# A change to a kernel

A Trainium2 kernel in Tile for eight cores. Each change is traced through the code before it is run; then its result is given, and at the end why.

## The inputs

From the reference program:

~~~python
kernel_name = 'mk_audio_tower_d1_tok_audfeat1024_r4_dab1db'
~~~

The reference program's inputs, by name, type and shape, before any split over the cores:

~~~text
x: bfloat16 [16, 128, 750]
L0_tok_W: bfloat16 [256, 128]
L0_tok_b: bfloat16 [256]
L0_attn_Wd: bfloat16 [2, 256, 64]
L0_attn_bd: bfloat16 [2, 64]
L0_attn_Wi: bfloat16 [2, 256, 64]
L0_attn_bi: bfloat16 [2, 64]
L0_attn_A_log: bfloat16 [2, 64]
L0_attn_Wo: bfloat16 [2, 64, 256]
L0_attn_bo: bfloat16 [2, 256]
L0_attn_Ws: bfloat16 [2, 64, 256]
L0_attn_bs: bfloat16 [2, 256]
L0_attn_gamma: bfloat16 [256]
L0_attn_beta: bfloat16 [256]
L0_ffn_router_w: bfloat16 [16, 256]
L0_ffn_correction_bias: bfloat16 [16]
L0_ffn_gate_w: bfloat16 [16, 256, 64]
L0_ffn_up_w: bfloat16 [16, 256, 64]
L0_ffn_down_w: bfloat16 [16, 64, 256]
L0_ffn_shared_gate_w: bfloat16 [512, 256]
L0_ffn_shared_up_w: bfloat16 [512, 256]
L0_ffn_shared_down_w: bfloat16 [256, 512]
~~~

## The kernel

This version passes the check below. Parts that the changes do not touch are left out, as marked.

~~~python
import numpy as np
import ml_dtypes
import concourse.tile as tile
from contextlib import ExitStack
from concourse import mybir
from concourse.replica_groups import get_cc_xor_peer_info
BF = mybir.dt.bfloat16
F32 = mybir.dt.float32
AF = mybir.ActivationFunctionType
ALU = mybir.AluOpType
AX = mybir.AxisListType
NT = 12
P = 125
T = 750
EPS = 1e-5
# ... lines 16 to 20 left out
def _ewma_consts():
    a = 0.9
    s = np.arange(T)[:, None]
    t = np.arange(T)[None, :]
    d = np.abs(t - s).astype(np.float64)
    wf = np.where(s == 0, 1.0, 0.1) * np.where(t >= s, a ** d, 0.0)
    wb = np.where(s == T - 1, 1.0, 0.1) * np.where(t <= s, a ** d, 0.0)
    K = 0.5 * (wf + wb)
    k0 = np.stack([K[P * i:P * i + P, P * i:P * i + P] for i in (0, 1, 5)], axis=1)
    V = np.zeros((P, 6, 12))
    C = np.zeros((12, T))
    p = np.arange(P)
    for m in range(6):
        vf = 0.05 * a ** (P - 1 - p)
# ... lines 35 to 41 left out
        for i in range(6):
            if i > m:
                C[m, P * i:P * i + P] = a ** (p + 1 + P * (i - m - 1))
            if i < m:
                C[6 + m, P * i:P * i + P] = a ** (P - p + P * (m - i - 1))
    return k0, V, C
def _blobs():
    k0, V, C = _ewma_consts()
    ident = np.eye(128)
    cen = (np.eye(256) - 1.0 / 256).reshape(2, 128, 256).transpose(1, 0, 2).reshape(128, 512)
    pad = lambda z: np.concatenate([z, np.zeros((128 - z.shape[0], z.shape[1]))], 0)
    ones = np.full((128, 64), 1.0 / 256)
    a = np.concatenate([pad(k0.reshape(P, 375)), pad(V.reshape(P, 72))], 1)
    sel = np.zeros((5, 256))
    sel[[0, 2, 4], 64] = 1.0
    sel[[0, 2, 4], 128 + 0] = 1.0
    b = np.concatenate([cen, ones, pad(sel)], 1)
# ... lines 59 to 62 left out
    return _bf(ident), _bf(a), _bf(C), _bf(b), r
def kernel(tc, ins, outs):
# ... lines 65 to 72 left out
    V, S, G, PE = nc.vector, nc.scalar, nc.gpsimd, nc.tensor
    EN = mybir.EngineType
    with ExitStack() as es:
        wp = es.enter_context(tc.sbuf_pool(name="w", bufs=1))
        wf = es.enter_context(tc.sbuf_pool(name="wf", bufs=4))
        pp = es.enter_context(tc.psum_pool(name="ps", bufs=8))
        es.enter_context(tc.manual_schedule(engines={EN.PE, EN.Activation, EN.DVE, EN.Pool, EN.SP}))
        wks = ExitStack()
        wk = wks.enter_context(tc.sbuf_pool(name="wk", bufs=2))
        def sb(shape, dt=BF, name=None):
            return wp.tile(shape, dt, name=name)
        def ps(shape=(128, 512), dt=F32):
            return pp.tile(list(shape), dt, tag="ps", name="ps")
        wt = sb([128, 512], name="wt")
        V.memset(wt[:], 0.0)
        xs = sb([128, 2, T], name="xs")
        ident_t = sb([128, 128], name="ident")
# ... lines 90 to 94 left out
        W = sb([128, 2, 128], name="W")
        nc.scalar.dma_start(out=W[:], in_=ins["L0_tok_W"].rearrange("(k p) c -> p k c", p=128))
        S.preload_act_table_set("natural_log_exp_and_others")
        B = sb([128, 832], name="B")
        nc.sync.dma_start(out=B[:], in_=dB[:, :])
        Cc = sb([12, T], name="Cc")
        nc.gpsimd.dma_start(out=Cc[:], in_=dC[:, :])
        R5 = sb([5, 256], name="R5")
        nc.gpsimd.dma_start(out=R5[0:1, :], in_=ins["L0_tok_b"][None, :])
        nc.gpsimd.dma_start(out=R5[1:3, :], in_=ins["L0_attn_bo"][:, :])
        nc.gpsimd.dma_start(out=R5[3:5, :], in_=ins["L0_attn_bs"][:, :])
        V6 = sb([6, 64], name="V6")
        nc.gpsimd.dma_start(out=V6[0:2, :], in_=ins["L0_attn_bd"][:, :])
        nc.gpsimd.dma_start(out=V6[2:4, :], in_=ins["L0_attn_bi"][:, :])
        nc.gpsimd.dma_start(out=V6[4:6, :], in_=ins["L0_attn_A_log"][:, :])
        Wdi = sb([128, 2, 2, 128], name="Wdi")
        nc.sync.dma_start(out=Wdi[:, :, :, 0:64].rearrange("p l k n -> p (l k) n"),
                          in_=ins["L0_attn_Wd"].rearrange("l (k p) n -> p (l k) n", p=128))
        nc.sync.dma_start(out=Wdi[:, :, :, 64:128].rearrange("p l k n -> p (l k) n"),
                          in_=ins["L0_attn_Wi"].rearrange("l (k p) n -> p (l k) n", p=128))
        WoS = sb([128, 2, 256], name="WoS")
        WsS = sb([128, 2, 256], name="WsS")
        for h in range(2):
            nc.sync.dma_start(out=WoS[64 * h:64 * h + 64], in_=ins["L0_attn_Wo"].rearrange("l n d -> n l d"))
            nc.sync.dma_start(out=WsS[64 * h:64 * h + 64], in_=ins["L0_attn_Ws"].rearrange("l n d -> n l d"))
        sg = sb([128, 4, 256], name="sg")
        su = sb([128, 4, 256], name="su")
        sd = sb([128, 2, 512], name="sd")
        nc.sync.dma_start(out=sg[:], in_=ins["L0_ffn_shared_gate_w"].rearrange("(k p) c -> p k c", p=128))
        nc.sync.dma_start(out=su[:], in_=ins["L0_ffn_shared_up_w"].rearrange("(k p) c -> p k c", p=128))
        rw = sb([16, 256], name="rw")
        nc.sync.dma_start(out=rw[:], in_=ins["L0_ffn_router_w"][:, :])
        Rc = sb([128, 16], F32, name="Rc")
        nc.sync.dma_start(out=Rc[:], in_=dR[:, :])
        cb16 = sb([128, 16], name="cb16")
        nc.sync.dma_start(out=cb16[:], in_=ins["L0_ffn_correction_bias"][None, :].broadcast_to([128, 16]))
        gwr = sb([128, 2, 16, 64], name="gwr")
        uwr = sb([128, 2, 16, 64], name="uwr")
        dwn = sb([128, 12, 256], name="dwn")
        for k in range(2):
            nc.sync.dma_start(out=gwr[:, k], in_=ins["L0_ffn_gate_w"][:, 128 * k:128 * k + 128, :].rearrange("e p h -> p e h"))
            nc.sync.dma_start(out=uwr[:, k], in_=ins["L0_ffn_up_w"][:, 128 * k:128 * k + 128, :].rearrange("e p h -> p e h"))
        nc.sync.dma_start(out=sd[:], in_=ins["L0_ffn_shared_down_w"].rearrange("(k p) c -> p k c", p=128))
        for m in range(8):
            nc.sync.dma_start(out=dwn[:, 4 + m, :], in_=ins["L0_ffn_down_w"][:, 8 * m:8 * m + 8, :])
        ident = ident_t[:]
        def k0(i):
            v = 0 if i == 0 else (2 if i == 5 else 1)
            return A[0:P, 125 * v:125 * v + 125]
        def vrow(i):
            return A[0:P, 375 + 12 * i:387 + 12 * i]
# ... lines 146 to 153 stand in the diff
        G.memset(BD[:], 0.0)
        ZZ = sb([128, 2, 256], name="ZZ")
        ZZc = sb([128, 4, 256], name="ZZc")
        for b in range(2):
            G.memset(ZZc[64 - 64 * b:128 - 64 * b, b, :], 0.0)
        stz = sb([128, 2, 128], name="stz")
        G.memset(stz[:], 0.0)
        G.memset(stz[64:128, 0, 64:65], 1.0)
        G.memset(stz[0:64, 1, 0:1], 1.0)
        V6d = sb([6, 2, 64], name="V6d")
# ... lines 164 to 173 stand in the diff
                PE.matmul(w[:], lhsT=wt[:, 0:128], rhs=wt[:], start=True, stop=True)
        warm(6)
        xT = sb([P, 2, 6, 128], name="xT")
        E = sb([128, 2, T], name="E")
        for b in range(2):
# ... lines 179 to 197 stand in the diff
            for q in range(3):
# ... lines 199 to 296 stand in the diff
            t = wk.tile([128, 375], F32, name="t")
            V.tensor_scalar(t[:], xd, bd, CAP, op0=ALU.add, op1=ALU.min)
            return t
        def soft_e(t):
            S.activation(t[:], t[:], AF.Exp)
            S.activation(t[:], t[:], AF.Ln, bias=1.0)
        def delta(xd, bd, t):
            dl = wk.tile([128, 375], F32, name="dl")
            V.scalar_tensor_tensor(dl[:], xd, bd, t[:], op0=ALU.add, op1=ALU.max)
            return dl
        def decay(l, dl):
            dc = wk.tile([128, 375], F32, name="dc")
            S.activation(dc[:], dl[:], AF.Exp, scale=nA[:, l:l + 1])
            return dc
        def drive(xu, bu, dl):
            dr = wk.tile([128, 375], F32, name="dr")
            V.scalar_tensor_tensor(dr[:], xu, bu, dl[:], op0=ALU.add, op1=ALU.mult)
            return dr
        def scan(hs, j, dc, dr):
            V.tensor_tensor_scan(hs[:, 375 * j:375 * j + 375], dc[:], dr[:],
                                 0.0 if j == 0 else hs[:, 374:375], op0=ALU.mult, op1=ALU.add)
        def pre0(j, u):
            pd = ps()
# ... lines 320 to 389 stand in the diff
            p1 = ps()
            for k in range(2):
                PE.matmul(p1[:, 0:128], lhsT=tr[:, k, :], rhs=Wdi[:, 1, k, :], start=(k == 0), stop=(k == 1))
            for k in range(2):
                PE.matmul(zmp[:, s:s + 1], lhsT=tr[:, 2 + k, :], rhs=ones[:, 0:1], start=(k == 0), stop=(k == 1))
# ... lines 395 to 519 stand in the diff
        WX = sb([128, 2, 256], name="WX")
        def residual_pieces():
# ... lines 522 to 527 stand in the diff
                yield
            p1 = ps()
            for k in range(2):
                PE.matmul(p1[:, 128 * k:128 * k + 128], lhsT=W[:, k, :], rhs=ident, start=True, stop=True)
            S.copy(WT[:], p1[:, 0:256])
            yield
            for k in range(2):
                pt = ps((128, 4, 128), BF)
                for m in range(4):
                    PE.transpose(pt[:, m, :], sd[:, k, 128 * m:128 * m + 128], ident)
                S.copy(dwn[:, 0:4, 128 * k:128 * k + 128], pt[:])
                yield
        N = NT
        lg = sb([P, N, 16], F32, name="lg")
        cb = sb([128, 16], F32, name="cb")
        cw = sb([P, N, 16, 8], name="cw")
# ... lines 544 to 556 stand in the diff
            pl = ps((P, N, 16))
            for g in range(N):
                for k in range(2):
                    PE.matmul(pl[:, g, :], lhsT=xfT[:, k, P * g:P * g + P], rhs=rT[:, k, :], start=(k == 0), stop=(k == 1))
            S.activation(lg[:], pl[:], AF.Tanh, scale=0.5)
        def router():
            fl = lambda a: a.rearrange("p a b -> p (a b)")
            sc = rt([N, 16], "sc")
            V.tensor_scalar(sc[:], lg[:], 0.5, 0.5, op0=ALU.mult, op1=ALU.add)
            yield
            sbv = rt([N, 16], "sbv")
            V.tensor_tensor(sbv[:], sc[:], cb[0:P, None, :].broadcast_to([P, N, 16]), op=ALU.add)
            pr = sbv[:].rearrange("p t (g h) -> p (t g) h", h=2)
            mx = rt([N * 4, 2], "mx")
            sm = rt([N * 4, 2], "sm")
            V.tensor_tensor(fl(mx[:]), pr[:, :, 0], pr[:, :, 1], op=ALU.max)
            V.tensor_tensor(fl(sm[:]), pr[:, :, 0], pr[:, :, 1], op=ALU.add)
            yield
            ga = rt([N * 4], "ga")
            gs = rt([N, 4], "gs")
            V.tensor_tensor(ga[:], sm[:, :, 0], sm[:, :, 1], op=ALU.max)
            V.tensor_tensor(fl(gs[:]), mx[:, :, 0], mx[:, :, 1], op=ALU.add)
            V.tensor_tensor(fl(gs[:]), fl(gs[:]), ga[:], op=ALU.max)
            yield
            gj = gs[:, :, None, :].broadcast_to([P, N, 4, 4])
            gi = gs[:, :, :, None].broadcast_to([P, N, 4, 4])
            c1 = rt([N, 4, 4], "c1")
            V.tensor_tensor(c1[:], gj, gi, op=ALU.subtract)
            V.tensor_tensor(c1[:], c1[:], Rc[0:P, None, :].broadcast_to([P, N, 16]).rearrange("p t (a b) -> p t a b", a=4), op=ALU.is_gt)
            yield
            rk = rt([N * 4], "rk")
            V.tensor_reduce(rk[:], c1[:].rearrange("p t a b -> p (t a) b"), axis=AX.X, op=ALU.add)
            pen = rt([N, 4], "pen")
            V.tensor_scalar(fl(pen[:]), rk[:], 1.5, -1e30, op0=ALU.is_gt, op1=ALU.mult)
            V.tensor_tensor(mkp[:, :, 0:16].rearrange("p t (g e) -> p t g e", g=4), sbv[:].rearrange("p t (g e) -> p t g e", g=4),
                            pen[:, :, :, None].broadcast_to([P, N, 4, 4]), op=ALU.add)
            yield
            t8 = rt([N, 8], "t8")
            for g in range(N):
                V.max(t8[:, g, :], mkp[:, g, 0:16])
            yield
            V.memset(t8[:, :, 4:8], -3e30)
            for g in range(N):
                V.match_replace(mrp[:, g, :], t8[:, g, :], mkp[:, g, :], -5e30)
            yield
            wv = rt([N, 16], "wv")
            V.scalar_tensor_tensor(wv[:], mrp[:, :, 0:16], -4e30, sc[:], op0=ALU.is_lt, op1=ALU.mult)
            ws = rt([N], "ws")
            V.tensor_reduce(ws[:], wv[:], axis=AX.X, op=ALU.add)
            V.tensor_scalar(ws[:], ws[:], 1e-20, None, op0=ALU.add)
            V.reciprocal(ws[:], ws[:])
            V.tensor_tensor(wv[:], wv[:], ws[:, :, None].broadcast_to([P, N, 16]), op=ALU.mult)
            yield
            for c in range(4):
                V.tensor_copy(cw[:, 3 * c:3 * c + 3], wv[:, 3 * c:3 * c + 3, :, None].broadcast_to([P, 3, 16, 8]))
            yield
        def spread(c):
            pc = ps()
            for q in range(3):
                g = 3 * c + q
                PE.matmul(pc[:, P * q:P * q + P], lhsT=cw[:, g].rearrange("p e r -> p (e r)"), rhs=ident[0:P, 0:P], start=True, stop=True)
            S.copy(cbc[:, 375 * c:375 * c + 375], pc[:, 0:375])
        H = sb([128, 12, NT * P], name="H")
        def gate_up(m, t0, n, how):
            cs = slice(t0, t0 + n)
            pg = ps()
            for k in range(2):
                PE.matmul(pg[:, 0:n], lhsT=gw[:, k, m, :], rhs=xfT[:, k, cs], start=(k == 0), stop=(k == 1))
            pu = ps()
            for k in range(2):
                PE.matmul(pu[:, 0:n], lhsT=uw[:, k, m, :], rhs=xfT[:, k, cs], start=(k == 0), stop=(k == 1))
            sl = wf.tile([128, 500], BF, name="sl")
            S.activation(sl[:, 0:n], pg[:, 0:n], AF.Silu)
            if how == "p":
                uc = wf.tile([128, 500], BF, name="uc")
                S.copy(uc[:, 0:n], pu[:, 0:n])
                G.tensor_tensor(H[:, m, cs], sl[:, 0:n], uc[:, 0:n], op=ALU.mult)
                return
            if how != "d":
                s2 = wf.tile([128, 500], BF, name="sw")
                (G if how == "wg" else V).tensor_tensor(s2[:, 0:n], sl[:, 0:n], cbc[:, cs], op=ALU.mult)
                sl = s2
            V.tensor_tensor(H[:, m, cs], sl[:, 0:n], pu[:, 0:n], op=ALU.mult)
        outv = out.rearrange("b t d -> (b t) d").rearrange("(r g p) d -> p r g d", r=8, p=P)
        def down(g, eng):
            b, i = divmod(g, 6)
            ts = slice(P * i, P * i + P)
            po = ps((P, 256))
            PE.matmul(po[:], lhsT=E[:, b, ts], rhs=WT[:], start=True, stop=False)
            PE.matmul(po[:], lhsT=hsx[:, b, ts], rhs=WX[:, b, :], start=False, stop=False)
            for m in range(12):
                PE.matmul(po[:], lhsT=H[:, m, P * g:P * g + P], rhs=dwn[:, m, :], start=False, stop=(m == 11))
            if eng is S:
                S.copy(ob[0:P, g, :], po[:])
            else:
                V.tensor_copy(ob[0:P, g, :], po[:])
        def send(cc, i, g0, n):
            c, q0 = divmod(g0, 3)
            ev = every[c][:].rearrange("p r q d -> p (r q d)")[:, 2048 * q0:2048 * (q0 + n)].rearrange("p (r f) -> p r f", r=8)
            mine = ob[:, g0:g0 + n]
            for arm in tc.SwitchCoreId([EN.Pool, EN.SP], n=128):
                rank = arm.logical % 8
                to = get_cc_xor_peer_info(arm.logical, rank, node_id_4=arm.node_id_4)
                cc.remote_dma(ev[:, rank], mine.rearrange("p q d -> p (q d)"), remote_sem=cc.sems[i],
                              pid=to.peer_pid, routing_id=to.peer_routing_id, dma_engine_mask=to.peer_dma_mask)
                if rank:
                    continue
                total = 0
                for r in range(8):
                    fr = get_cc_xor_peer_info(arm.logical + r, r, node_id_4=arm.node_id_4)
                    total += bin(fr.peer_dma_mask).count("1")
                cc.wait_inc(cc.sems[i], total, acquire=[ev])
                land = ev.rearrange("p r (q d) -> p r q d", q=n)
                for q in range(n):
                    nc.sync.dma_start(out=outv[0:112, :, g0 + q, :], in_=land[0:112, :, q])
                    nc.sync.dma_start(out=outv[112:P, :, g0 + q, :], in_=land[112:P, :, q])
        rit = router()
        def step(n=1):
            for _ in range(n):
# ... lines 676 to 691 stand in the diff
            def flush(i):
                g0, n = sends[i]
                for g in range(g0, g0 + n):
                    down(g, V if g == 11 else S)
                send(cc, i, g0, n)
            for m in range(4, 12):
                gate_up(m, 0, 375, "p" if m % 2 else "d")
                if m == 9:
                    spread(0)
                elif m == 10:
# ... lines 702 to 711 stand in the diff
                    if m == 6:
                        flush(c - 1)
            for i in range(3, 6):
                flush(i)
~~~

## The check

Each version is built for the chip and then run in the instruction-level simulator with its race detector on. The run must end, and the outputs must be finite and agree with the reference within bounds. A version can fail by a data race, a semaphore race, a deadlock, NaN or inf, wrong values, a read of memory that it has not written, or a refusal by the build. The simulator fills memory that was never written with NaN and refuses most reads of bytes that still belong to an earlier tile. Tile gives a tile its slot at its first write; tiles of one tag take their slots in the order in which the code first writes them, while other ready work may be reordered; a deadlock over slots is found when the kernel is built.

## Change 1, to the kernel above

~~~diff
--- before.py
+++ after.py
@@ -146,8 +146,6 @@
         cen = B[:, 0:512].rearrange("p (k m) -> p k m", k=2)
         ones = B[:, 512:576]
         sel = B[0:5, 576:832].rearrange("p (b m) -> p b m", b=2)
-        epsc = sb([128, 1], F32, name="epsc")
-        G.memset(epsc[:], EPS)
         one128 = sb([128, 128], name="one128")
         G.memset(one128[:], 1.0 / 256)
         BD = sb([128, 2, 2, 128], name="BD")
@@ -164,10 +162,7 @@
         for dp in range(2):
             G.tensor_copy(V6d[:, dp, :], V6[:])
         hsx = sb([128, 2, T], name="hsx")
-        G.memset(hsx[64:128, 0, :], 1.0)
-        G.memset(hsx[0:64, 1, :], 1.0)
         ob = sb([128, NT, 256], name="ob")
-        G.memset(ob[96:128], 0.0)
         def warm(n):
             w = ps()
             for _ in range(n):
@@ -179,19 +174,33 @@
             pt = ps((P, 6, 128), BF)
             for i in range(6):
                 PE.transpose(pt[:, i, :], xs[:, b, P * i:P * i + P], ident)
-            if b == 0:
-                V.tensor_copy(xT[:, b], pt[:])
-            else:
-                S.copy(xT[:, b, 0:3], pt[:, 0:3])
-                V.tensor_copy(xT[:, b, 3:6], pt[:, 3:6])
+            V.tensor_copy(xT[:, b, 0:3], pt[:, 0:3])
+            S.copy(xT[:, b, 3:6], pt[:, 3:6])
         vs = sb([12, 2, 128], name="vs")
         for b in range(2):
             pv = ps((12, 128))
             for i in range(6):
                 PE.matmul(pv[:], lhsT=vrow(i), rhs=xT[:, b, i, :], start=(i == 0), stop=(i == 5))
             (V.tensor_copy if b == 0 else S.copy)(vs[:, b, :], pv[:])
-        WT = sb([128, 256], name="WT")
-        WcT = sb([128, 256], name="WcT")
+        T1 = sb([128, 2, 128], name="T1")
+        p1 = ps()
+        for m in range(2):
+            for k in range(2):
+                PE.matmul(p1[:, 128 * m:128 * m + 128], lhsT=cen[:, k, 128 * m:128 * m + 128], rhs=W[:, k, :], start=(k == 0), stop=(k == 1))
+        S.copy(T1[:].rearrange("p k n -> p (k n)"), p1[:, 0:256])
+        p1 = ps()
+        for k in range(2):
+            PE.matmul(p1[:, 8 * k:8 * k + 5], lhsT=R5[:, 128 * k:128 * k + 128], rhs=ident[0:5, 0:5], start=True, stop=True)
+        RT = sb([128, 2, 5], name="RT")
+        V.tensor_copy(RT[:], p1[:, 0:16].rearrange("p (k f) -> p k f", k=2)[:, :, 0:5])
+        rs = sb([128, 2, 2], name="rs")
+        G.tensor_tensor(rs[:, :, 0:1], RT[:, :, 1:2], RT[:, :, 3:4], op=ALU.add)
+        rsf = sb([128, 2, 1], F32, name="rsf")
+        G.tensor_tensor(rsf[:], RT[:, :, 0:1], RT[:, :, 2:3], op=ALU.add)
+        G.tensor_tensor(rs[:, :, 1:2], rsf[:], RT[:, :, 4:5], op=ALU.add)
+        G.memset(hsx[64:128, 0, :], 1.0)
+        G.memset(hsx[0:64, 1, :], 1.0)
+        G.memset(ob[96:128], 0.0)
         def ewma(b, j):
             pe = ps()
             PE.matmul(pe[:, 0:375], lhsT=vs[:, b, :], rhs=Cc[:, 375 * j:375 * j + 375], start=True, stop=False)
@@ -199,98 +208,91 @@
                 i = 3 * j + q
                 PE.matmul(pe[:, P * q:P * q + P], lhsT=xT[:, b, i, :], rhs=k0(i), start=False, stop=(q == 2))
             return pe
-        pE = {}
-        pE[0, 0] = ewma(0, 0)
-        V.tensor_copy(E[:, 0, 0:375], pE[0, 0][:, 0:375])
-        p1 = ps()
-        for k in range(2):
-            PE.matmul(p1[:, 8 * k:8 * k + 5], lhsT=R5[:, 128 * k:128 * k + 128], rhs=ident[0:5, 0:5], start=True, stop=True)
-        RT = sb([128, 2, 5], name="RT")
-        V.tensor_copy(RT[:], p1[:, 0:16].rearrange("p (k f) -> p k f", k=2)[:, :, 0:5])
-        pE[1, 0] = ewma(1, 0)
-        S.copy(E[:, 1, 0:375], pE[1, 0][:, 0:375])
-        p1 = ps()
-        for k in range(2):
-            PE.matmul(p1[:, 0:256], lhsT=W[:, k, :], rhs=cen[:, k, :], start=(k == 0), stop=(k == 1))
-        V.tensor_copy(WcT[:], p1[:, 0:256])
-        rs = sb([128, 2, 2], name="rs")
-        G.tensor_tensor(rs[:, :, 0:1], RT[:, :, 1:2], RT[:, :, 3:4], op=ALU.add)
-        pb = ps()
-        for m in range(2):
-            for k in range(2):
-                PE.matmul(pb[:, m:m + 1], lhsT=cen[:, k, 128 * m:128 * m + 128], rhs=RT[:, k, 0:1], start=(k == 0), stop=(k == 1))
+        sq = sb([128, 2, T], name="sq")
+        r1 = sb([128, T], F32, name="r1")
+        M = sb([128, 128], name="M")
+        bcf = sb([128, 2], F32, name="bcf")
+        bcb = sb([128, 2], name="bcb")
+        bsq = sb([128, 2], name="bsq")
+        g2 = sb([128, 1], F32, name="g2")
+        eps1 = sb([128, 1], F32, name="eps1")
         bcol = sb([128, 8], F32, name="bcol")
-        V.tensor_copy(bcol[:, 0:2], pb[:, 0:2])
-        sq = sb([128, 2, 2, T], name="sq")
-        r1 = sb([128, T], F32, name="r1")
-        def hcen(b, m, j):
-            ph = ps()
-            PE.matmul(ph[:, 0:375], lhsT=WcT[:, 128 * m:128 * m + 128], rhs=E[:, b, 375 * j:375 * j + 375], start=True, stop=True)
-            return ph
-        def sq_act(ph, b, m, j):
-            S.activation(sq[:, b, m, 375 * j:375 * j + 375], ph[:, 0:375], AF.Square, bias=bcol[:, m:m + 1])
-        def sq_dve(ph, b, m, j):
-            xc = wk.tile([128, 500], BF, name="xc")
-            V.tensor_scalar(xc[:, 0:375], ph[:, 0:375], bcol[:, m:m + 1], None, op0=ALU.add)
-            V.tensor_tensor(sq[:, b, m, 375 * j:375 * j + 375], xc[:, 0:375], xc[:, 0:375], op=ALU.mult)
+        def quad(b, j):
+            py = ps()
+            PE.matmul(py[:, 0:375], lhsT=M[:], rhs=E[:, b, 375 * j:375 * j + 375], start=True, stop=True)
+            return py
+        def prod(py, b, j):
+            cs = slice(375 * j, 375 * j + 375)
+            V.scalar_tensor_tensor(sq[:, b, cs], py[:, 0:375], g2[:, 0:1], E[:, b, cs], op0=ALU.add, op1=ALU.mult)
         def ones_sum(j):
             pr = ps()
             for b in range(2):
-                for m in range(2):
-                    PE.matmul(pr[64 * b:64 * b + 64, 0:375], lhsT=ones, rhs=sq[:, b, m, 375 * j:375 * j + 375], start=(m == 0), stop=(m == 1))
+                PE.matmul(pr[64 * b:64 * b + 64, 0:375], lhsT=ones, rhs=sq[:, b, 375 * j:375 * j + 375], start=True, stop=True)
             return pr
-        def rstd_act(pr, j):
+        def ln1(pr, j):
+            S.activation(r1[:, 375 * j:375 * j + 375], pr[:, 0:375], AF.Ln, bias=eps1[:])
+        def exp1(j):
             cs = slice(375 * j, 375 * j + 375)
-            S.activation(r1[:, cs], pr[:, 0:375], AF.Ln, bias=epsc[:])
             S.activation(r1[:, cs], r1[:, cs], AF.Exp, scale=-0.5)
-        pE[0, 1] = ewma(0, 1)
-        h = [hcen(0, 0, 0), hcen(0, 1, 0)]
-        V.tensor_copy(E[:, 0, 375:750], pE[0, 1][:, 0:375])
-        h += [hcen(1, 0, 0), hcen(1, 1, 0)]
-        pE[1, 1] = ewma(1, 1)
-        sq_act(h[0], 0, 0, 0)
-        sq_dve(h[2], 1, 0, 0)
-        sq_act(h[1], 0, 1, 0)
-        sq_dve(h[3], 1, 1, 0)
-        rsf = sb([128, 2, 1], F32, name="rsf")
-        G.tensor_tensor(rsf[:], RT[:, :, 0:1], RT[:, :, 2:3], op=ALU.add)
-        G.tensor_tensor(rs[:, :, 1:2], rsf[:], RT[:, :, 4:5], op=ALU.add)
-        W0 = sb([128, 2, 128], name="W0")
+        pE00 = ewma(0, 0)
+        V.tensor_copy(E[:, 0, 0:375], pE00[:, 0:375])
+        pb = ps()
+        for m in range(2):
+            for k in range(2):
+                PE.matmul(pb[:, m:m + 1], lhsT=cen[:, k, 128 * m:128 * m + 128], rhs=RT[:, k, 0:1], start=(k == 0), stop=(k == 1))
+        V.tensor_copy(bcb[:], pb[:, 0:2])
+        pM = ps()
+        for k in range(2):
+            PE.matmul(pM[:, 0:128], lhsT=T1[:, k, :], rhs=T1[:, k, :], start=(k == 0), stop=(k == 1))
+        V.tensor_copy(M[:], pM[:, 0:128])
+        pE10 = ewma(1, 0)
+        S.copy(E[:, 1, 0:375], pE10[:, 0:375])
+        V.tensor_copy(bcf[:], pb[:, 0:2])
+        V.tensor_tensor(bsq[:], bcf[:], bcf[:], op=ALU.mult)
+        pg = ps()
+        for k in range(2):
+            PE.matmul(pg[:, 0:1], lhsT=W[:, k, :], rhs=bcb[:, k:k + 1], start=(k == 0), stop=(k == 1))
+        for k in range(2):
+            PE.matmul(pg[:, 1:2], lhsT=one128[:], rhs=bsq[:, k:k + 1], start=(k == 0), stop=(k == 1))
+        y00 = quad(0, 0)
+        V.tensor_scalar(g2[:], pg[:, 0:1], 2.0, None, op0=ALU.mult)
+        V.tensor_scalar(eps1[:], pg[:, 1:2], EPS, None, op0=ALU.add)
+        y10 = quad(1, 0)
+        pE01 = ewma(0, 1)
+        prod(y00, 0, 0)
+        S.copy(E[:, 0, 375:750], pE01[:, 0:375])
+        pE11 = ewma(1, 1)
+        prod(y10, 1, 0)
+        S.copy(E[:, 1, 375:750], pE11[:, 0:375])
+        Gm = sb([128, 2, 64], name="Gm")
         p1 = ps()
-        for m in range(2):
-            for k in range(2):
-                PE.matmul(p1[:, 128 * m:128 * m + 128], lhsT=cen[:, k, 128 * m:128 * m + 128], rhs=Wdi[:, 0, k, :], start=(k == 0), stop=(k == 1))
-        S.copy(E[:, 1, 375:750], pE[1, 1][:, 0:375])
-        V.tensor_copy(W0[:].rearrange("p k n -> p (k n)"), p1[:, 0:256])
-        h = [hcen(0, 0, 1), hcen(0, 1, 1), hcen(1, 0, 1), hcen(1, 1, 1)]
+        for k in range(2):
+            PE.matmul(p1[:, 0:128], lhsT=T1[:, k, :], rhs=Wdi[:, 0, k, :], start=(k == 0), stop=(k == 1))
+        S.copy(Gm[:].rearrange("p u n -> p (u n)"), p1[:, 0:128])
+        y01 = quad(0, 1)
         pr0 = ones_sum(0)
-        sq_act(h[0], 0, 0, 1)
-        rstd_act(pr0, 0)
+        y11 = quad(1, 1)
         pc6 = ps()
         for u in range(2):
             for dp in range(2):
                 hh = slice(64 * dp, 64 * dp + 64)
                 for k in range(2):
-                    PE.matmul(pc6[hh, u:u + 1], lhsT=W0[:, k, 64 * u:64 * u + 64], rhs=RT[:, k, 0:1], start=(k == 0), stop=(k == 1))
+                    PE.matmul(pc6[hh, u:u + 1], lhsT=Wdi[:, 0, k, 64 * u:64 * u + 64], rhs=bcb[:, k:k + 1], start=(k == 0), stop=(k == 1))
                 for k in range(2):
                     PE.matmul(pc6[hh, 2 + u:3 + u], lhsT=Wdi[:, 1, k, 64 * u:64 * u + 64], rhs=rs[:, k, 0:1], start=(k == 0), stop=(k == 1))
         for m in range(2):
             for k in range(2):
                 PE.matmul(pc6[:, 10 + m:11 + m], lhsT=cen[:, k, 128 * m:128 * m + 128], rhs=rs[:, k, 1:2], start=(k == 0), stop=(k == 1))
         PE.matmul(pc6[:, 4:10], lhsT=V6d[:].rearrange("p a n -> p (a n)"), rhs=ident[0:6, 0:6], start=True, stop=True)
-        Gm = sb([128, 2, 64], name="Gm")
-        p1 = ps()
-        for k in range(2):
-            PE.matmul(p1[:, 0:128], lhsT=W[:, k, :], rhs=W0[:, k, :], start=(k == 0), stop=(k == 1))
-        sq_dve(h[2], 1, 0, 1)
+        ln1(pr0, 0)
+        exp1(0)
+        prod(y01, 0, 1)
+        prod(y11, 1, 1)
         vc = sb([128, 12], F32, name="vc")
         V.tensor_copy(vc[:], pc6[:, 0:12])
-        V.tensor_copy(Gm[:].rearrange("p u n -> p (u n)"), p1[:, 0:128])
         nA = sb([128, 2], F32, name="nA")
         at = sb([128, 2], F32, name="at")
         V.tensor_scalar(at[:], vc[:, 8:10], CAP, None, op0=ALU.min)
-        sq_act(h[1], 0, 1, 1)
-        sq_act(h[3], 1, 1, 1)
         hs1 = sb([128, T], name="hs1")
         hs2 = sb([128, T], name="hs2")
         def soft_t(xd, bd):
@@ -320,70 +322,60 @@
             for b in range(2):
                 PE.matmul(pd[64 * b:64 * b + 64, 0:375], lhsT=Gm[:, u, :], rhs=E[:, b, 375 * j:375 * j + 375], start=True, stop=True)
             return pd
-        def ucopy(pu):
-            ue = wk.tile([128, 375], F32, name="ue")
-            S.activation(ue[:], pu[:, 0:375], AF.Identity, bias=vc[:, 1:2])
-            return ue
-        def xdel(pd, j):
-            xd = wk.tile([128, 375], F32, name="xd")
-            V.scalar_tensor_tensor(xd[:], pd[:, 0:375], vc[:, 0:1], r1[:, 375 * j:375 * j + 375], op0=ALU.add, op1=ALU.mult)
+        def xdel(pd, g, j, name):
+            xd = wk.tile([128, 375], F32, name=name)
+            V.scalar_tensor_tensor(xd[:], pd[:, 0:375], g, r1[:, 375 * j:375 * j + 375], op0=ALU.add, op1=ALU.mult)
             return xd
-        def xinp(ue, j):
-            xu = wk.tile([128, 375], F32, name="xu")
-            G.tensor_tensor(xu[:], ue[:], r1[:, 375 * j:375 * j + 375], op=ALU.mult)
-            return xu
         gw = sb([128, 2, 12, 128], name="gw")
         uw = sb([128, 2, 12, 128], name="uw")
         def permute(dst, srcr, k):
             G.tensor_copy(dst[:, k, 4:12, :].rearrange("p m (e r) -> p m e r", e=16),
                           srcr[:, k].rearrange("p e (m r) -> p m e r", m=8))
-        permute(gw, gwr, 0)
+        def turn(src):
+            pt = ps((128, 4, 128), BF)
+            for m in range(4):
+                PE.transpose(pt[:, m, :], src(m), ident)
+            return pt
         pd0, pu0 = pre0(0, 0), pre0(0, 1)
-        ue0 = ucopy(pu0)
-        xd0 = xdel(pd0, 0)
-        t0 = soft_t(xd0[:], vc[:, 4:5])
-        xu0 = xinp(ue0, 0)
         pr1 = ones_sum(1)
         pd1, pu1 = pre0(1, 0), pre0(1, 1)
-        S.activation(t0[:], t0[:], AF.Exp)
-        S.activation(r1[:, 375:750], pr1[:, 0:375], AF.Ln, bias=epsc[:])
-        S.activation(t0[:], t0[:], AF.Ln, bias=1.0)
-        S.activation(r1[:, 375:750], r1[:, 375:750], AF.Exp, scale=-0.5)
+        xd0 = xdel(pd0, vc[:, 0:1], 0, "xd")
+        t0 = soft_t(xd0[:], vc[:, 4:5])
+        ln1(pr1, 1)
+        exp1(1)
         S.activation(at[:], at[:], AF.Exp)
         S.activation(at[:], at[:], AF.Ln, bias=1.0)
+        soft_e(t0)
+        xu0 = xdel(pu0, vc[:, 1:2], 0, "xu")
+        V.tensor_tensor(at[:], at[:], vc[:, 8:10], op=ALU.max)
+        xd1 = xdel(pd1, vc[:, 0:1], 1, "xd")
+        t1 = soft_t(xd1[:], vc[:, 4:5])
+        V.tensor_scalar(nA[:], at[:], -1.0, None, op0=ALU.mult)
+        dl0 = delta(xd0[:], vc[:, 4:5], t0)
+        ue1 = wk.tile([128, 375], F32, name="ue")
+        S.activation(ue1[:], pu1[:, 0:375], AF.Identity, bias=vc[:, 1:2])
+        xu1 = wk.tile([128, 375], F32, name="xu")
+        G.tensor_tensor(xu1[:], ue1[:], r1[:, 375:750], op=ALU.mult)
+        permute(gw, gwr, 0)
+        permute(uw, uwr, 0)
+        trs = []
+        for s, srcw in enumerate((WoS, WsS)):
+            tr = sb([128, 4, 128], name=f"tr{s}")
+            trs.append((tr, turn(lambda q: srcw[:, q // 2, 128 * (q % 2):128 * (q % 2) + 128])))
+        pgw = [turn(lambda m: sg[:, m, 128 * k:128 * k + 128]) for k in range(2)]
+        warm(7)
+        soft_e(t1)
+        dc0 = decay(0, dl0)
+        dr0 = drive(xu0[:], vc[:, 6:7], dl0)
+        dl1 = delta(xd1[:], vc[:, 4:5], t1)
+        S.copy(trs[0][0][:], trs[0][1][:])
+        dc1 = decay(0, dl1)
+        scan(hs1, 0, dc0, dr0)
+        S.copy(trs[1][0][:], trs[1][1][:])
+        dr1 = drive(xu1[:], vc[:, 6:7], dl1)
         V.tensor_tensor(bcol[:, 4:5], vc[:, 2:3], vc[:, 5:6], op=ALU.add)
         V.tensor_tensor(bcol[:, 5:6], vc[:, 3:4], vc[:, 7:8], op=ALU.add)
-        dl0 = delta(xd0[:], vc[:, 4:5], t0)
-        xd1 = xdel(pd1, 1)
-        t1 = soft_t(xd1[:], vc[:, 4:5])
-        trs, pzm = [], ps()
-        for s, srcw in enumerate((WoS, WsS)):
-            tr = sb([128, 4, 128], name=f"tr{s}")
-            pt = ps((128, 4, 128), BF)
-            for l in range(2):
-                for k in range(2):
-                    PE.transpose(pt[:, 2 * l + k, :], srcw[:, l, 128 * k:128 * k + 128], ident)
-            trs.append((tr, pt))
-        V.tensor_tensor(at[:], at[:], vc[:, 8:10], op=ALU.max)
-        V.tensor_scalar(nA[:], at[:], -1.0, None, op0=ALU.mult)
-        pgw = []
-        for k in range(2):
-            pt = ps((128, 4, 128), BF)
-            for m in range(4):
-                PE.transpose(pt[:, m, :], sg[:, m, 128 * k:128 * k + 128], ident)
-            pgw.append(pt)
-        ue1 = ucopy(pu1)
-        xu1 = xinp(ue1, 1)
-        S.activation(t1[:], t1[:], AF.Exp)
-        dc0 = decay(0, dl0)
-        S.activation(t1[:], t1[:], AF.Ln, bias=1.0)
-        dr0 = drive(xu0[:], vc[:, 6:7], dl0)
-        dl1 = delta(xd1[:], vc[:, 4:5], t1)
-        scan(hs1, 0, dc0, dr0)
-        S.copy(trs[0][0][:], trs[0][1][:])
-        dc1 = decay(0, dl1)
-        dr1 = drive(xu1[:], vc[:, 6:7], dl1)
-        S.copy(trs[1][0][:], trs[1][1][:])
+        scan(hs1, 1, dc1, dr1)
         zmp = ps()
         for s in range(2):
             tr = trs[s][0]
@@ -395,125 +387,147 @@
             for q in range(2):
                 S.copy(BD[64 * q:64 * q + 64, s, :, 64 * q:64 * q + 64],
                        p1[64 * q:64 * q + 64, 0:128].rearrange("p (u n) -> p u n", u=2))
+        zm = sb([128, 4], F32, name="zm")
         for k in range(2):
             S.copy(gw[:, k, 0:4, :], pgw[k][:])
-        zm = sb([128, 4], F32, name="zm")
         V.tensor_copy(zm[:, 0:2], zmp[:, 0:2])
-        scan(hs1, 1, dc1, dr1)
-        permute(uw, uwr, 0)
-        permute(gw, gwr, 1)
-        permute(uw, uwr, 1)
+        for b in range(2):
+            hh = slice(64 * b, 64 * b + 64)
+            for dst, srcw, c in ((b, WoS, 0), (2 + b, WsS, 1)):
+                G.tensor_tensor(ZZc[hh, dst, :], srcw[hh, 1, :], zm[hh, c:c + 1].broadcast_to([64, 256]), op=ALU.subtract)
         pds = []
-        for j in range(2):
-            cs = slice(375 * j, 375 * j + 375)
-            for u in range(2):
-                pd = ps()
-                PE.matmul(pd[:, 0:375], lhsT=BD[:, 0, u, :], rhs=hs1[:, cs], start=True, stop=False)
-                PE.matmul(pd[:, 0:375], lhsT=BD[:, 1, u, :], rhs=hs1[:, T - 1:T].broadcast_to([128, 375]), start=False, stop=True)
-                pds.append(pd)
+        def state_mm(u, j):
+            pd = ps()
+            PE.matmul(pd[:, 0:375], lhsT=BD[:, 0, u, :], rhs=hs1[:, 375 * j:375 * j + 375], start=True, stop=False)
+            pds.append(pd)
+        def const_mm(i, u):
+            PE.matmul(pds[i][:, 0:375], lhsT=BD[:, 1, u, :], rhs=hs1[:, T - 1:T].broadcast_to([128, 375]), start=False, stop=True)
+        state_mm(0, 0)
+        state_mm(1, 0)
+        const_mm(0, 0)
+        state_mm(0, 1)
+        const_mm(2, 0)
+        const_mm(1, 1)
+        state_mm(1, 1)
+        const_mm(3, 1)
         t0 = soft_t(pds[0][:, 0:375], bcol[:, 4:5])
         t1 = soft_t(pds[2][:, 0:375], bcol[:, 4:5])
         soft_e(t0)
         dl0 = delta(pds[0][:, 0:375], bcol[:, 4:5], t0)
         soft_e(t1)
+        dr0 = drive(pds[1][:, 0:375], bcol[:, 5:6], dl0)
         dc0 = decay(1, dl0)
-        dr0 = drive(pds[1][:, 0:375], bcol[:, 5:6], dl0)
         dl1 = delta(pds[2][:, 0:375], bcol[:, 4:5], t1)
         dc1 = decay(1, dl1)
         scan(hs2, 0, dc0, dr0)
         dr1 = drive(pds[3][:, 0:375], bcol[:, 5:6], dl1)
+        scan(hs2, 1, dc1, dr1)
+        WT = sb([128, 256], name="WT")
+        WcT = sb([128, 256], name="WcT")
+        p1 = ps()
+        for k in range(2):
+            PE.matmul(p1[:, 0:256], lhsT=W[:, k, :], rhs=cen[:, k, :], start=(k == 0), stop=(k == 1))
+        S.copy(WcT[:], p1[:, 0:256])
+        for k in range(2):
+            pt = turn(lambda m: su[:, m, 128 * k:128 * k + 128])
+            S.copy(uw[:, k, 0:4, :], pt[:])
+        rT = sb([128, 2, 16], name="rT")
+        pt = ps((128, 2, 16), BF)
+        for k in range(2):
+            PE.transpose(pt[:, k, :], rw[:, 128 * k:128 * k + 128], ident[0:16, 0:16])
+        S.copy(rT[:], pt[:])
+        S.preload_act_table_set("silu_and_others")
+        warm(4)
+        cc2 = sb([128, 2, 2], F32, name="cc2")
+        xfT = sb([128, 2, NT * P], name="xfT")
+        ve = sb([P, NT], F32, name="ve")
+        rr = sb([P, NT], name="rr")
+        mhalf = sb([P, NT], F32, name="mhalf")
+        G.memset(mhalf[:], -0.5)
+        pm, aux, xcs, s2s, rbs = {}, {}, {}, {}, {}
+        def hc2(c):
+            b, j = divmod(c, 2)
+            cs = slice(375 * j, 375 * j + 375)
+            for m in range(2):
+                ms = slice(128 * m, 128 * m + 128)
+                pm[c, m] = ps()
+                PE.matmul(pm[c, m][:, 0:375], lhsT=WcT[:, ms], rhs=E[:, b, cs], start=True, stop=False)
+                PE.matmul(pm[c, m][:, 0:375], lhsT=ZZc[:, b, ms], rhs=hs2[:, cs], start=False, stop=True)
+        def cen2(c, m, eng):
+            if m == 0:
+                xcs[c] = wf.tile([128, 2, 375], BF, name="xcc")
+            col = cc2[:, c // 2, m:m + 1]
+            if eng is S:
+                S.activation(xcs[c][:, m, :], pm[c, m][:, 0:375], AF.Identity, bias=col)
+            else:
+                V.tensor_scalar(xcs[c][:, m, :], pm[c, m][:, 0:375], col, None, op0=ALU.add)
+        def sq2(c):
+            s2s[c] = wf.tile([128, 2, 375], BF, name="s2")
+            V.tensor_tensor(s2s[c][:], xcs[c][:], xcs[c][:], op=ALU.mult)
+        def var2(c):
+            aux[c] = ps()
+            for q in range(3):
+                for m in range(2):
+                    PE.matmul(aux[c][0:P, q:q + 1], lhsT=s2s[c][:, m, P * q:P * q + P], rhs=one128[:, 0:1], start=(m == 0), stop=(m == 1))
+        def ve2(c):
+            gs = slice(3 * c, 3 * c + 3)
+            V.tensor_scalar(ve[:, gs], aux[c][0:P, 0:3], EPS, None, op0=ALU.add)
+            G.tensor_tensor(rr[:, gs], ve[:, gs], mhalf[:, gs], op=ALU.pow)
+        def rstd2(c):
+            for q in range(3):
+                g = 3 * c + q
+                PE.matmul(aux[c][:, 16 + P * q:16 + P * q + P], lhsT=rr[:, g:g + 1].broadcast_to([P, 128]), rhs=ident[0:P, 0:P], start=True, stop=True)
+        def rcopy2(c):
+            rbs[c] = wf.tile([128, 375], BF, name="rb")
+            S.copy(rbs[c][:], aux[c][:, 16:391])
+        def norm2(c):
+            V.tensor_tensor(xfT[:, :, 375 * c:375 * c + 375], xcs[c][:], rbs[c][:, None, :].broadcast_to([128, 2, 375]), op=ALU.mult)
+        hc2(0)
+        hc2(2)
+        pcc = ps()
         for b in range(2):
             hh = slice(64 * b, 64 * b + 64)
-            oh = slice(64 - 64 * b, 128 - 64 * b)
-            p1 = ps()
-            PE.matmul(p1[:, 0:256], lhsT=sel[:, b, :], rhs=R5[:], start=True, stop=True)
-            S.copy(ZZ[oh, b, :], p1[oh, 0:256])
-            bc = lambda q, c: zm[q, c:c + 1].broadcast_to([64, 256])
-            G.tensor_tensor(ZZc[hh, b, :], WoS[hh, 1, :], bc(hh, 0), op=ALU.subtract)
-            G.tensor_tensor(ZZc[hh, 2 + b, :], WsS[hh, 1, :], bc(hh, 1), op=ALU.subtract)
-            G.tensor_copy(ZZ[hh, b, :], WsS[hh, 1, :])
-        rT = sb([128, 2, 16], name="rT")
-        warm(4)
-        for dst, srcw in ((uw, su),):
-            for k in range(2):
-                pt = ps((128, 4, 128), BF)
-                for m in range(4):
-                    PE.transpose(pt[:, m, :], srcw[:, m, 128 * k:128 * k + 128], ident)
-                S.copy(dst[:, k, 0:4, :], pt[:])
-        scan(hs2, 1, dc1, dr1)
-        pt = ps((128, 2, 16), BF)
-        for k in range(2):
-            PE.transpose(pt[:, k, :], rw[:, 128 * k:128 * k + 128], ident[0:16, 0:16])
-        S.copy(rT[:], pt[:])
-        warm(4)
-        cc2 = sb([128, 4], F32, name="cc2")
-        for b in range(2):
-            hh = slice(64 * b, 64 * b + 64)
-            pcc = ps()
             for m in range(2):
-                PE.matmul(pcc[:, m:m + 1], lhsT=ZZc[hh, 2 + b, 128 * m:128 * m + 128], rhs=hs2[hh, T - 1:T], start=True, stop=True)
-            V.tensor_tensor(cc2[:, 2 * b:2 * b + 2], pcc[:, 0:2], vc[:, 10:12], op=ALU.add)
-        xfT = sb([128, 2, NT * P], name="xfT")
-        r2 = sb([128, 4, 375], F32, name="r2")
-        pm, s2 = {}, {}
-        def hc2(c, m):
-            b, j = divmod(c, 2)
-            ph = ps()
-            ms, cs = slice(128 * m, 128 * m + 128), slice(375 * j, 375 * j + 375)
-            PE.matmul(ph[:, 0:375], lhsT=WcT[:, ms], rhs=E[:, b, cs], start=True, stop=False)
-            PE.matmul(ph[:, 0:375], lhsT=ZZc[:, b, ms], rhs=hs2[:, cs], start=False, stop=True)
-            pm[c, m] = ph
-        def col2(c, m):
-            return cc2[:, 2 * (c // 2) + m:2 * (c // 2) + m + 1]
-        def sq2(c, m, eng):
-            s = wf.tile([128, 375], BF, name="uc")
-            s2[c, m] = s
-            if eng is S:
-                S.activation(s[:], pm[c, m][:, 0:375], AF.Square, bias=col2(c, m))
-            else:
-                xc = wk.tile([128, 500], BF, name="xc")
-                V.tensor_scalar(xc[:, 0:375], pm[c, m][:, 0:375], col2(c, m), None, op0=ALU.add)
-                V.tensor_tensor(s[:], xc[:, 0:375], xc[:, 0:375], op=ALU.mult)
-        def var2(c):
-            pv = ps()
-            for m in range(2):
-                PE.matmul(pv[:, 0:375], lhsT=one128[:], rhs=s2[c, m][:], start=(m == 0), stop=(m == 1))
-            return pv
-        def rstd2(c, pv):
-            S.activation(r2[:, c, :], pv[:, 0:375], AF.Ln, bias=epsc[:])
-            S.activation(r2[:, c, :], r2[:, c, :], AF.Exp, scale=-0.5)
-        def norm2(c):
-            for m in range(2):
-                V.scalar_tensor_tensor(xfT[:, m, 375 * c:375 * c + 375], pm[c, m][:, 0:375],
-                                       col2(c, m), r2[:, c, :], op0=ALU.add, op1=ALU.mult)
-        for c in range(2):
-            for m in range(2):
-                hc2(c, m)
-        sq2(0, 0, S)
-        sq2(0, 1, V)
-        pv0 = var2(0)
+                PE.matmul(pcc[:, 2 * b + m:2 * b + m + 1], lhsT=ZZc[hh, 2 + b, 128 * m:128 * m + 128], rhs=hs2[hh, T - 1:T], start=True, stop=True)
+        V.tensor_tensor(cc2[:], pcc[:, 0:4].rearrange("p (b m) -> p b m", b=2), vc[:, None, 10:12].broadcast_to([128, 2, 2]), op=ALU.add)
+        hc2(1)
+        cen2(0, 0, S)
+        cen2(0, 1, V)
+        sq2(0)
+        cen2(2, 0, S)
+        cen2(2, 1, S)
+        var2(0)
+        ve2(0)
+        hc2(3)
+        sq2(2)
+        cen2(1, 0, S)
+        cen2(1, 1, S)
+        var2(2)
+        ve2(2)
+        sq2(1)
+        rstd2(0)
         for m in range(2):
-            hc2(2, m)
-        sq2(1, 0, S)
-        sq2(1, 1, V)
-        rstd2(0, pv0)
-        pv1 = var2(1)
-        sq2(2, 0, S)
-        sq2(2, 1, S)
-        norm2(0)
-        rstd2(1, pv1)
-        for m in range(2):
-            hc2(3, m)
-        sq2(3, 0, S)
-        sq2(3, 1, V)
-        pv2 = var2(2)
-        rstd2(2, pv2)
-        norm2(1)
-        pv3 = var2(3)
-        rstd2(3, pv3)
-        S.preload_act_table_set("silu_and_others")
+            V.tensor_tensor(xfT[:, m, 0:375], xcs[0][:, m, :], aux[0][:, 16:391], op=ALU.mult)
+        cen2(3, 0, S)
+        cen2(3, 1, S)
+        var2(1)
+        ve2(1)
+        sq2(3)
+        rstd2(2)
+        rcopy2(2)
         norm2(2)
-        norm2(3)
+        def ln2_rest():
+            var2(3)
+            ve2(3)
+            yield
+            rstd2(1)
+            rcopy2(1)
+            norm2(1)
+            yield
+            rstd2(3)
+            rcopy2(3)
+            norm2(3)
+            yield
         wks.close()
         evp = es.enter_context(tc.sbuf_pool(name="evp", bufs=1))
         every = [evp.tile([128, 8, 3, 256], BF, name=f"every{c}") for c in range(4)]
@@ -522,6 +536,10 @@
             for b in range(2):
                 hh = slice(64 * b, 64 * b + 64)
                 oh = slice(64 - 64 * b, 128 - 64 * b)
+                p1 = ps()
+                PE.matmul(p1[:, 0:256], lhsT=sel[:, b, :], rhs=R5[:], start=True, stop=True)
+                S.copy(ZZ[oh, b, :], p1[oh, 0:256])
+                yield
                 p1 = ps()
                 PE.matmul(p1[:, 0:256], lhsT=stz[:, b, :], rhs=ZZ[:, b, :], start=True, stop=True)
                 S.copy(WX[oh, b, :], p1[oh, 0:256])
@@ -544,13 +562,22 @@
         cbc = xs[:].rearrange("p b t -> p (b t)")
         mkp = sb([P, N, 20], F32, name="mkp")
         mrp = sb([P, N, 20], F32, name="mrp")
-        G.tensor_copy(cb[:], cb16[:])
-        G.memset(mkp[:, :, 16:20], -3e30)
-        for b in range(2):
-            hh = slice(64 * b, 64 * b + 64)
-            G.tensor_copy(stz[hh, b, 64 - 64 * b:65 - 64 * b], hs2[hh, T - 1:T])
-            G.tensor_copy(WX[hh, b, :], WoS[hh, 1, :])
-            G.tensor_copy(hsx[hh, b, :], hs2[hh, :])
+        def pool_late():
+            G.tensor_copy(cb[:], cb16[:])
+            G.memset(mkp[:, :, 16:20], -3e30)
+            permute(gw, gwr, 1)
+            permute(uw, uwr, 1)
+            yield
+            for b in range(2):
+                hh = slice(64 * b, 64 * b + 64)
+                G.tensor_copy(ZZ[hh, b, :], WsS[hh, 1, :])
+                G.tensor_copy(stz[hh, b, 64 - 64 * b:65 - 64 * b], hs2[hh, T - 1:T])
+                G.tensor_copy(WX[hh, b, :], WoS[hh, 1, :])
+                yield
+            for b in range(2):
+                hh = slice(64 * b, 64 * b + 64)
+                G.tensor_copy(hsx[hh, b, :], hs2[hh, :])
+                yield
         def rt(shape, name, dt=F32):
             return sb([P] + shape, dt, name=name)
         def logits():
@@ -676,16 +703,25 @@
                 next(rit, None)
         def shared(u):
             c, m = divmod(u, 4)
-            gate_up(m, 375 * c, 375, "p" if u >= 3 and u % 2 else "d")
+            c = (0, 2, 1, 3)[c]
+            gate_up(m, 375 * c, 375, "p" if u % 2 == 0 and u < 14 else "d")
         rp = residual_pieces()
+        lr = ln2_rest()
+        pl = pool_late()
         for u in range(16):
             shared(u)
-            if u == 3:
+            next(lr, None)
+            if u == 6:
                 logits()
-            if u >= 4:
+            if u >= 3:
+                next(pl, None)
+            if u >= 7:
                 step()
-            if u >= 7:
                 next(rp, None)
+        for _ in pl:
+            pass
+        for _ in rp:
+            pass
         step(20)
         sends = [(0, 3), (3, 3), (6, 3), (9, 1), (10, 1), (11, 1)]
         with tc.collective(replica_groups=[list(range(8))], shared_outs=[e[:] for e in every], sems=len(sends)) as cc:
@@ -702,10 +738,8 @@
                     spread(1)
             for c in range(2, 4):
                 spread(c)
-            for m0 in (4, 8):
+            for m0 in (4, 6, 8, 10):
                 V.tensor_tensor(H[:, m0:m0 + 2, 0:375], H[:, m0:m0 + 2, 0:375], cbc[:, None, 0:375].broadcast_to([128, 2, 375]), op=ALU.mult)
-                for mm in (m0 + 2, m0 + 3):
-                    G.tensor_tensor(H[:, mm, 0:375], H[:, mm, 0:375], cbc[:, 0:375], op=ALU.mult)
             for c in range(1, 4):
                 for m in range(4, 12):
                     gate_up(m, 375 * c, 375, "wg" if (m % 2 == 0 and m < 11) else "wd")
~~~

### Trace

1. Hunks in order.
- Setup: `epsc` is removed; the memsets of `hsx` and `ob` move later on Pool.
- Front: `T1`, `RT`, `rs`, `rsf` are built earlier. `quad`/`prod` with `M`, `g2`, `eps1` replace the centred squares; `sq` halves; PSUM tag "ps" gets a new sequence.
- Layer 0: `xdel` takes a name, `xu0` is made on DVE, `turn` is added, and Pool work is reordered.
- Layer 1: `state_mm`/`const_mm`, `ZZc` earlier, `WcT` later, and silu tables loaded before the second norm.
- Second norm: `cen2`, `var2`, `ve2`, `rstd2`, `rcopy2`, with wf tags "xcc", "s2", "rb". `pcc` becomes one tile with four columns.
- Tail: generators `ln2_rest` and `pool_late`, chunk order (0, 2, 1, 3), and the H scaling all on DVE.

2. Is `epsc` still read? Its printed readers were `rstd_act`, the second `r1` Ln and the old `rstd2`, and all three are removed. `ln1` uses `bias=eps1[:]`, which `V.tensor_scalar(eps1[:], pg[:, 1:2], EPS, ...)` writes before `ln1(pr0, 0)`.

3. Is the quadratic form equal to the old variance? `T1[:, m, :]` is block m of CW, where C is the centring matrix. `pM` sums T1ᵀT1 over k, so M = WᵀCW. `bcb` is Cb, and `pg[:, 0:1]` is WᵀCb, doubled into `g2`. `prod` gives (Me + g2)·e, and `ones` (1/256) sums it over 128 partitions. `eps1` adds mean(Cb²) + EPS through `one128`. This is the mean of (CWe + Cb)². `Gm` = T1ᵀWdi = WᵀCWdi, and `pc6` uses Wdi with `bcb`, so both match the former products.

4. PSUM slots, eight of tag "ps". Numbering from `warm(6)` as 1: pt 2–3, pv 4–5, T1's p1 6, RT's p1 7, pE00 8, pb 9, pM 10, pE10 11, pg 12, y00 13, y10 14, pE01 15, pE11 16, p1 17, y01 18, pr0 19, y11 20, pc6 21. The last read of tile 9, `V.tensor_copy(bcf[:], pb[:, 0:2])`, is earlier than tile 17. Tile 13 is read by `prod(y00, 0, 0)` before tile 21.
Middle: pd0 to pu1 are 22–26, turns 27–30, warm 31, zmp 32, p1 33–34, pds 35–38. The `S.copy` lines that read `pgw` stand before tiles 37 and 38.
Late: WcT's p1 39, turns 40–42, warm 43, hc2(0) 44–45, hc2(2) 46–47, pcc 48, hc2(1) 49–50, aux0 51, hc2(3) 52–53, aux2 54, aux1 55, shared(0) 56–57, aux3 58. `cen2(0, 0, S)`, the last read of tile 44, precedes tile 52. aux1 is released by `rcopy2(1)` after u=1, before tile 63 in shared(3); aux3 is released after u=2, before 66. No slot cycle follows.

5. The wk and wf rings. "t", "dl", "dc", "dr" hold two tiles per layer, and the third of each comes after the first was scanned. "xd" and "xu" have two tiles each, "ue" one. "xcc" and "s2" have exactly four tiles on four slots, "rb" three.

6. Space is near the limit. In 32-byte steps: wp through `dwn` is 33664 (taking A as 447 columns from `_blobs`); through `E` 54016; through `Gm` 61856; through `cc2` 80480; with xfT, ve, rr, mhalf 86656; WX to cw 91584; mkp and mrp 93504; router tiles 98560; H 134560. wf adds 12288 + 6016 + 6016 + 3072 = 27392, giving 161952. `evp` adds 49152, giving 211104. The Trainium skill's SBUF page leaves about 208 KiB = 212992. It fits by under 2 KiB; the A tile's own line is left out.

7. Are xfT chunks written before they are read? u=0..3 reads chunk 0, u=4..7 chunk 2, u=8..11 chunk 1, u=12..15 chunk 3. `norm2(2)` precedes the loop, `norm2(1)` follows u=1 and `norm2(3)` follows u=2. `logits()` at u=6 comes after all four.

8. Pool's late writes: `permute(gw, gwr, 1)` runs at u=3, and only m ≥ 4 reads those columns. ZZ, stz and WX are filled at u=4 and 5, before `next(rp, None)` starts at u=7. `hsx` is written at u=6 and 7, before `down`. The name `pl` inside `logits` is local, so the generator survives.

9. The rsqrt path: `rstd2` writes aux columns 16 to 390, within 512 of one bank, after `rr`, which waits on `ve2`'s read of the same bank. `G.tensor_tensor(..., op=ALU.pow)` has SBUF operands only. The skill does not say whether Pool offers pow.

10. Now `pcc`. Formerly `pcc = ps()` stood inside `for b in range(2)`; now it stands before it. The matmul is `PE.matmul(pcc[:, 2 * b + m:2 * b + m + 1], lhsT=ZZc[hh, 2 + b, ...], rhs=hs2[hh, T - 1:T], start=True, stop=True)`. For b=0, `hh` is partitions 0–63, so rows start at 0 with K=64; columns 0 and 1. For b=1, `hh` is 64–127, the row tile at 64; columns 2 and 3. All four write 128 partitions of one bank.
Does anything separate m=1 of b=0 from m=0 of b=1? They are consecutive on PE, use different row groups, and share no operand bytes. PE queue order is all that stands between them.

11. Is queue order enough here? The Trainium skill's PSUM page says different row tiles cannot access the same bank at the same time, that software must synchronise them, and that one- or two-column cases give silently wrong sums. Different columns do not help, since the conflict is by bank and quadrant. Tile adds no wait between two TensorE instructions that write one tile, so nothing closes this.

12. Do other changed matmuls do the same? `pc6` groups over `dp` differ in column tile, with full K=128. Its V6d matmul (K=6) and `ewma` (K=12, then 125) start at row 0, so neither pairs two disjoint row tiles. `pg`, `var2` and `rstd2` all start at row 0. `pcc` is alone.

13. H scaling: `for m0 in (4, 6, 8, 10)` with two slices each covers 4 to 11 once, replacing the Pool half.

14. Weighing: arithmetic, slots, space and order close. The shared `pcc` bank puts row tiles 0 and 64 side by side with no ordering beyond the queue. It is met first, before any output. The remaining doubts (Pool pow, the tight space) rank below it. The forecast is a PSUM bank conflict, with some chance that the checker does not report it.

Verdict before the run: it fails with a data race (chance of passing: 27 in 100).

### Result

The version failed with a data race.

~~~text
concourse.bass_interp.WorkerRaceCondition: Worker process crashed during simulation: 1 (exit code 1), 2 (exit code 1), 3 (exit code 1), 4 (exit code 1), 5 (exit code 1), 6 (exit code 1), 7 (exit code 1), 8 (exit code 1)
Worker 1 raised bass_rust.PsumBankConflict: PSUM bank conflict (core 0): PE WRITE(ps_547) and the earlier PE WRITE(ps_547) both use PSUM bank 3, partitions 0-31, and nothing orders them: the earlier instruction is PE instruction #332 and engine PE is only synchronized with PE instructions through #312. PSUM collision: two Tensor Engine matmuls from different row tiles (stationary operands at SBUF partitions 0 and 64, tiling mode 64x128) write the same PSUM bank quadrant (partitions 0-127 and 0-127) without ordering. The PE array runs different row tiles of one tiling mode concurrently; on trn2 [cut]
Prior Instruction I-549 :  PE Matmult out=[dt.float32@ps_547_set+1:[[512, 128], [1, 1]]] in=[dt.bfloat16@hs2_351_set+749:[[750, 64], [1, 1]], dt.bfloat16@ZZc_173_set+640:[[1024, 64], [1, 128]]] start_tensor_calc=True stop_tensor_calc=True tile_size=(64, 128) tile_position=(0, 0) ldweights=False  layer=timed_kernel
Current Instruction I-550 :  PE Matmult out=[dt.float32@ps_547_set+2:[[512, 128], [1, 1]]] in=[dt.bfloat16@hs2_351_set+48749:[[750, 64], [1, 1]], dt.bfloat16@ZZc_173_set+66304:[[1024, 64], [1, 128]]] start_tensor_calc=True stop_tensor_calc=True tile_size=(64, 128) tile_position=(64, 0) ldweights=False  layer=timed_kernel
Prior Instruction Traceback:
File "kernel.py", line 491, in kernel
PE.matmul(pcc[:, 2 * b + m:2 * b + m + 1], lhsT=ZZc[hh, 2 + b, 128 * m:128 * m + 128], rhs=hs2[hh, T - 1:T], start=True, stop=True)
~~~

## Trying a fix

Steps 10 and 11 found this: `ps_547` is `pcc`, and I-549 (b=0, m=1, tile position (0, 0)) and I-550 (b=1, m=0, (64, 0)) both write bank 3 unordered. Each row tile needs its own PSUM tile; no other printed pair repeats the slip.

~~~diff
--- before.py
+++ after.py
@@ -485,10 +485,10 @@
         hc2(0)
         hc2(2)
-        pcc = ps()
         for b in range(2):
             hh = slice(64 * b, 64 * b + 64)
+            pcc = ps()
             for m in range(2):
-                PE.matmul(pcc[:, 2 * b + m:2 * b + m + 1], lhsT=ZZc[hh, 2 + b, 128 * m:128 * m + 128], rhs=hs2[hh, T - 1:T], start=True, stop=True)
-        V.tensor_tensor(cc2[:], pcc[:, 0:4].rearrange("p (b m) -> p b m", b=2), vc[:, None, 10:12].broadcast_to([128, 2, 2]), op=ALU.add)
+                PE.matmul(pcc[:, m:m + 1], lhsT=ZZc[hh, 2 + b, 128 * m:128 * m + 128], rhs=hs2[hh, T - 1:T], start=True, stop=True)
+            V.tensor_tensor(cc2[:, b, :], pcc[:, 0:2], vc[:, 10:12], op=ALU.add)
         hc2(1)
         cen2(0, 0, S)
~~~

The two row tiles now write separate tiles, and any reuse of a slot waits for the DVE read. One more "ps" tile shifts the count: hc2(3) becomes 53 and 54, and `cen2(0, 1, V)` and `cen2(2, 0, S)` release 45 and 46 earlier; aux1 and aux3 become 56 and 59, released before 64 and 67. SBUF is unchanged. Pool `pow` and the later code have not yet been shown to run, which is the main doubt. Chance of passing: 82 in 100.

The patched version passed the check.

The run confirms that the patched version passes, `pow` and slot order included; it was not run on a chip. The patch cures the fault and gives up only the shared tile and the single add, which becomes two. "Each row tile needs its own PSUM tile" is too strong: one tile would also do with the b=0 columns read before b=1's first matmul, so that a wait separates them. That alternative was not run.

## Why change 1 failed

Two row tiles of one tiling mode may not write the same PSUM bank and quadrant at the same time, and software must order them; the Trainium skill's PSUM page gives the rule, and the message applies it. Before the change, `pcc = ps()` inside the b loop kept the two row tiles in separate tiles. On a chip the sums could be silently wrong: the page reports that at one or two columns per matmul, and these have one. This kernel on a chip: not run.

The trace in hindsight. The forecast was right. Step 10 found the hoisted `pcc`, and step 11 decided the case by noting that queue order on PE does not separate row tiles; both hold. Step 1 is loose where it lists `T1` among the tiles built earlier, since `T1` is new in this change; nothing rests on that. Step 6 took an A tile of 447 columns from `_blobs`, since its own line is left out; its total of 211104 bytes leaves a margin of about 1,700 under about 212,800. That space use and Pool's `ALU.pow` in step 9 remain in the patched version, whose pass settles them for the build and the simulator only. The numbering of step 4 does not remain: the second `pcc` moves every later "ps" tile on by one. The failing version reached the simulator, so its own build had found no deadlock over slots. Step 12's claim that `pcc` is alone agrees with the pass.

To carry over. When a PSUM tile is hoisted out of a loop whose trips place the contraction in different row tiles (here partitions 0 and 64), check that no two row tiles then write one bank and quadrant without a wait between them; disjoint columns and PE queue order do not separate them.
